# A change to a kernel

A Trainium2 kernel in raw Bass. Each change is traced through the code before it is run; then its result is given, and at the end why.

## The inputs

From the reference program:

~~~python
kernel_name = 'mk_flamingo_gated_d2_seqx_r4_f0cb65'
~~~

The reference program's inputs, by name, type and shape:

~~~text
x: float32 [16, 100, 256]
ctx_1024: float32 [16, 361, 256]
mask_Bx1xSxS2_bk1: bool [16, 1, 100, 361]
g_xattn: float32 [2]
g_ffn: float32 [2]
L0_xattn_Wq: float32 [256, 256]
L0_xattn_bq: float32 [256]
L0_xattn_Wk: float32 [256, 256]
L0_xattn_bk: float32 [256]
L0_xattn_Wv: float32 [256, 256]
L0_xattn_bv: float32 [256]
L0_xattn_Wo: float32 [256, 256]
L0_xattn_bo: float32 [256]
L0_ffn_W_gate_router: float32 [256, 8]
L0_ffn_expert_bias: float32 [8]
L0_ffn_Wg: float32 [8, 256, 192]
L0_ffn_Wu: float32 [8, 256, 192]
L0_ffn_Wd: float32 [8, 192, 256]
L0_ffn_Wg_s: float32 [256, 192]
L0_ffn_Wu_s: float32 [256, 192]
L0_ffn_Wd_s: float32 [192, 256]
L1_xattn_W_q: float32 [256, 256]
L1_xattn_W_k: float32 [256, 256]
L1_xattn_W_v: float32 [256, 256]
L1_xattn_W_o: float32 [256, 256]
L1_xattn_b_o: float32 [256]
L1_ffn_gate_W: float32 [8, 256]
L1_ffn_gate_b: float32 [8]
L1_ffn_wi_W: float32 [1024, 256]
L1_ffn_wi_b: float32 [1024]
L1_ffn_wo_W: float32 [256, 1024]
L1_ffn_wo_b: float32 [256]
L1_ffn_lora_A: float32 [8, 4, 256]
L1_ffn_lora_B: float32 [8, 1024, 4]
~~~

## The kernel

This version passes the check below. Parts that the changes do not touch are left out, as marked.

~~~python
import concourse.bass as bass
from concourse import mybir
from contextlib import ExitStack
F32 = mybir.dt.float32
BF16 = mybir.dt.bfloat16
U8 = mybir.dt.uint8
U32 = mybir.dt.uint32
ALU = mybir.AluOpType
ACT = mybir.ActivationFunctionType
AX = mybir.AxisListType
B, S, S2, D, H = 16, 100, 361, 256, 16
HD = D // H
P = 128
KT = D // P
HH = H // KT
GB = 4
NG = B // GB
GT = GB * S
# ... lines 19 to 22 left out
E, F = 8, 192
FTOT = F + E * F
NFT0 = -(-F // P) + E * F // P
E1, R1, F1 = 8, 4, 1024
NFT1 = F1 // P
EPS = 1e-5
ROUTE_EPS = 1e-20
MASKED = -1e15
SCALE = float(HD) ** -0.5
KPART = [0, 0, 0, 1, 1, 2]
QPART = [0, 1, 2, 0, 1, 0]
NST = len(KPART)
# ... lines 35 to 37 left out
def build(nc, io, out):
    ctx = ExitStack()
    with ctx:
        def sb(name, shape, dt=F32):
            return ctx.enter_context(nc.sbuf_tensor(name, shape, dt))
        def sem(name):
            return ctx.enter_context(nc.semaphore(name))
        def dram(name, shape, dt):
            return nc.dram_tensor(name, shape, dt, kind="Internal").ap()
        ps = ctx.enter_context(nc.psum_tensor("ps", [P, 8, 512], F32))
        x_sb = sb("x_sb", [S, B, D])
        ident = sb("ident", [P, P])
        iota8 = sb("iota8", [S, E])
        w_attn = [{n: sb(f"w{n}{l}", [P, KT, D]) for n in "qkvo"} for l in range(2)]
        bq4 = [sb(f"bq4_{l}", [P, KT]) for l in range(2)]
        bk = [sb(f"bk_{l}", [P, KT]) for l in range(2)]
        bv_b = sb("bv_b", [S, D])
        bo_b = [sb(f"bo_b{l}", [S, D]) for l in range(2)]
        gates = sb("gates", [P, 4])
        stat = sb("stat", [S, B, 6])
        mean_var = sb("mean_var", [S, B, 2])
        var_eps = sb("var_eps", [S, B])
        rstd = sb("rstd", [S, B])
        neg_half = sb("neg_half", [S, B])
        xn = sb("xn", [S, GB, D])
        xT = sb("xT", [P, KT, B * S])
# ... lines 64 to 78 stand in the diff
        sa = [{n: sem(f"a{l}_{n}") for n in AN} for l in range(2)]
        AD = ("ctx", "kst", "mload")
        sd = [{n: [sem(f"a{l}_{n}{p}") for p in range(2)] for n in AD} for l in range(2)]
        for l in range(2):
            sd[l]["kload"] = [[sem(f"a{l}_kload{half}{p}") for p in range(2)] for half in range(2)]
        s0 = {n: sem(f"f0_{n}") for n in ("lgT", "lg_copied", "lg", "sc", "rt", "wT", "wT_copied", "w_stored", "w_bc",
                                          "g", "u", "silu", "gu", "h", "y", "y_copied", "yT", "x")}
        s1 = {n: sem(f"f1_{n}") for n in ("lgT", "lg_copied", "lg", "rt", "rT", "rT_copied", "h_ready", "h", "y",
# ... lines 87 to 108 stand in the diff
        mp = asb("mp", [H, MROWS, S], BF16)
        masku = [asb(f"masku{p}", [S, S2], U8) for p in range(2)]
        maskTu = [asb(f"maskTu{p}", [P, NKT, S], U8) for p in range(2)]
        biasq = [asb(f"biasq{p}", [S, S2], BF16) for p in range(2)]
        biasT = [asb(f"biasT{p}", [P, NKT, S], BF16) for p in range(2)]
        ident_bf = asb("ident_bf", [P, P], BF16)
# ... lines 115 to 120 left out
        Wr = asb("Wr", [P, KT, E])
        ebias = asb("ebias", [S, E])
        Wg = asb("Wg", [P, KT, FTOT])
        Wu = asb("Wu", [P, KT, FTOT])
        Wd = asb("Wd", [P, NFT0, D])
# ... lines 126 to 131 left out
        oh = asb("oh", [S, 2, B, E])
        wsel = asb("wsel", [S, B, E])
        wsum = asb("wsum", [S, B])
# ... lines 135 to 143 stand in the diff
        wib = asb("wib", [P, NFT1])
        woT = Wu[:, :, :].rearrange("p k f -> p (k f)")[:, 0:NFT1 * D].rearrange("p (t n) -> p t n", t=NFT1)
        wob = asb("wob", [P, KT])
        BT = asb("BT", [E1 * R1, F1])
# ... lines 148 to 152 left out
        def tile_rows0(i):
            return F - P if i == 1 else P
        def scaled(i):
# ... lines 156 to 172 stand in the diff
                    sp.wait_ge(a["v_ready"], START + 2 * (n - 1))
                    sp.sem_inc(s_held, 1)
                    if l == 0:
                        sp.wait_ge(a["biasT"], START + n - 1)
# ... lines 177 to 190 left out
            def stack_load(l, n, p, idx, half, fresh):
# ... lines 192 to 195 left out
                if not fresh:
                    sp.wait_ge(a["sT"], START + NKT * NHG * (n - 2) + NKT * NHG // 2 * (half + 1))
                    sp.sem_inc(s_held, 1)
                c = slice(half * HH * S2, (half + 1) * HH * S2)
                sp.dma_start(KS[p][0:SROWS, c],
                             scr_k[p].rearrange("j k (d h) n -> (j k d) (h n)", h=H)[:, c]).then_inc(d["kload"][half][p], 16)
# ... lines 202 to 214 stand in the diff
                    stack_load(l, b + 2, u, i + 1, 0, False)
                if has_ctx:
                    ctx_load(l, b + 3, 1 - u, False)
                if has_k:
                    stack_load(l, b + 2, u, i + 1, 1, False)
            def attn(l):
# ... lines 221 to 240 stand in the diff
            sp.wait_ge(s0["w_stored"], START + 16)
            with sp.Fori(0, NG) as g:
                sp.wait_ge(s0["h"], START + scaled(NFT0 - 1) * g)
                sp.sem_inc(s_held, 1)
                sp.dma_start(wbc[:, :, :], scr_w[:, bass.ds(g * GT, GT)].partition_broadcast(P)).then_inc(s0["w_bc"], 16)
            attn(1)
            with sp.Fori(0, NG) as g:
                sp.wait_ge(s1["x"], START + GB * (g + 1))
                sp.sem_inc(s_held, 1)
                sp.dma_start(out[bass.ds(g * GB, GB)].rearrange("b s d -> s b d"),
                             x_sb[:, bass.ds(g * GB, GB), :]).then_inc(s_out, 16)
            sp.wait_ge(s_out, 16 * NG)
        @block.gpsimd
        def _(pool):
# ... lines 255 to 266 stand in the diff
                pool.sem_inc(s_held, 1)
                if not fresh:
                    pool.wait_ge(a["max"], START + H * (n - 1))
                    pool.sem_inc(s_held, 1)
                nc.gpsimd.tensor_scalar(biasq[p][:, :], masku[p][:, :], MASKED, None, ALU.mult).then_inc(a["bias"], 1)
            def biasT_(n, p, fresh):
                a, d = sa[0], sd[0]
                if not fresh:
                    pool.wait_ge(a["sT"], START + 3 * NHG * (n - 1))
                    pool.sem_inc(s_held, 1)
                nc.gpsimd.tensor_scalar(biasT[p][:, :, :], maskTu[p][:, :, :], MASKED, None, ALU.mult).then_inc(a["biasT"], 1)
            def k3(l, n):
                a = sa[l]
# ... lines 280 to 291 stand in the diff
                        k3(l, n)
                        if l == 0:
                            bias(n, u, i + 1, False)
# ... lines 295 to 301 stand in the diff
                    pool.wait_ge(s0["gu"], START + NFT0 * g + i + 1)
                    pool.wait_ge(s0["y"], START + NFT0 * g + i - 1)
                    e = (i - 2) * P // F
# ... lines 305 to 309 left out
                    else:
                        half = F * (e + 1) - (i - 2) * P
                        nc.gpsimd.tensor_tensor(hh[i % 2][0:half, :], gu[i % 2][0:half, :], wbc[0:half, e, :],
                                                ALU.mult).then_inc(s0["h"], 1)
# ... lines 314 to 332 stand in the diff
            act.dma_start(gates[:, 0:2], io["g_xattn"].partition_broadcast(P)).then_inc(s_const, 16)
            act.dma_start(gates[:, 2:4], io["g_ffn"].partition_broadcast(P)).then_inc(s_const, 16)
            act.dma_start(iota8[:, :], io["iota8"].partition_broadcast(S)).then_inc(s_const, 16)
# ... lines 336 to 383 stand in the diff
                    act.wait_ge(d["kst"][stored[0]], 16 * NST * stored[1])
                act.wait_ge(a["k_ready"], START + KT * n + m + 1)
                nc.scalar.activation(kp[:, 0, m, :], ps[:, 4 + m, 0:S2], ACT.Identity, bias=bk[l][:, m:m + 1]).then_inc(a["k1"], 1)
            def k_second(l, n):
                a = sa[l]
                act.wait_ge(a["k_rest1"], START + KT * (n + 1))
                nc.scalar.activation(kp[:, 1, :, :], kr[:, :, :], ACT.Copy).then_inc(a["k2"], 1)
            def v_copy(l, n, p, part):
                a = sa[l]
                act.wait_ge(a["v_ready"], START + 2 * n + part + 1)
                if part == 0:
                    nc.scalar.activation(V1[p][:, 0:2, :, 0:HD],
                                         ps[:, 4, :].rearrange("p (t h e) -> p t h e", t=2, h=H), ACT.Copy).then_inc(a["v_copied"], 1)
                else:
                    nc.scalar.activation(V1[p][0:KROWS[2], 2, :, 0:HD],
                                         ps[0:KROWS[2], 5, 0:D].rearrange("p (h e) -> p h e", h=H), ACT.Copy).then_inc(a["v_copied"], 1)
# ... lines 400 to 420 left out
            def step(l, b, u, i, has_o, has_k, has_b):
# ... lines 422 to 429 left out
                if has_k:
# ... lines 431 to 449 stand in the diff
                step(l, 0, 0, 0, False, True, True)
                step(l, 1, 1, 0, True, True, True)
                with act.Fori(1, B // 2 - 1) as i:
# ... lines 453 to 456 left out
                copy_o(l, B - 1)
# ... lines 458 to 464 stand in the diff
            nc.scalar.activation(wT[:, :].rearrange("e (g n) -> e g n", g=NG), ps[0:E, 0:NG, 0:GT], ACT.Copy).then_inc(s0["wT_copied"], 1)
            with act.Fori(0, NG) as g:
                for i in range(NFT0):
                    rows = tile_rows0(i)
                    act.wait_ge(s0["g"], START + NFT0 * g + i + 1)
                    act.wait_ge(s0["gu"], START + NFT0 * g + max(i - 1, 0))
# ... lines 471 to 482 stand in the diff
                for i in range(NFT1):
                    act.wait_ge(s1["h_ready"], START + NFT1 * g + i + 1)
                    act.wait_ge(s1["y"], START + NFT1 * g + i + 1)
                    nc.scalar.activation(hh[i % 2][:, :], ps[:, i % 2, 0:GT], ACT.Relu, bias=wib[:, i:i + 1]).then_inc(s1["h"], 1)
                act.wait_ge(s1["y"], START + NFT1 * (g + 1) + 2)
                for k in range(KT):
                    nc.scalar.activation(yT[:, k, :], ps[:, 4 + k, 0:GT], ACT.Identity,
# ... lines 490 to 536 stand in the diff
                for t in range(B):
# ... lines 538 to 549 left out
            def route():
                r = s0["rt"]
                sh = [S, B, E]
# ... lines 553 to 583 left out
            def k_rest(l, n, m):
                a = sa[l]
                if m == 0:
                    dve.wait_ge(a["k3"], START + n)
                dve.wait_ge(a["k1"], START + KT * n + m + 1)
                nc.vector.scalar_tensor_tensor(kr[:, m, :], ps[:, 4 + m, 0:S2], bk[l][:, m:m + 1], kp[:, 0, m, :],
                                               ALU.add, ALU.subtract).then_inc(a["k_rest1"], 1)
# ... lines 591 to 629 left out
            def add_attention(l, b):
                a = sa[l]
                dve.wait_ge(a["wo"], START + b + 1)
                nc.vector.tensor_tensor(xb[:, :], ps[0:S, 7, D:2 * D], bo_b[l][:, :], ALU.add).then_inc(a["addb"], 1)
                dve.wait_ge(a["addb"], START + b + 1)
# ... lines 635 to 641 stand in the diff
                    divide(l, b - 1)
                if has_k:
                    k_rest(l, b + 2, 1)
# ... lines 645 to 650 left out
                if has_o:
                    stats(p, b - 1, sa[l]["x"], b)
                if has_b:
                    maxima(l, b + 1, 1 - u, 12, H)
# ... lines 655 to 666 stand in the diff
                    for u in range(2):
                        step(l, 2 * i + u, u, i, True, True, True)
                for b in (B - 2, B - 1):
# ... lines 670 to 687 stand in the diff
                    b = g * GB + t
                    dve.wait_ge(s["yT"], START + KT * g + t // 2 + 1)
                    nc.vector.scalar_tensor_tensor(x_sb[:, b, :], ps[0:S, 6 + t // 2, (t % 2) * D:(t % 2 + 1) * D],
                                                   gates[0:S, 2 + l:3 + l], x_sb[:, b, :],
# ... lines 692 to 698 stand in the diff
                    dve.wait_ge(s0["silu"], START + NFT0 * g + i + 1)
# ... lines 700 to 703 left out
                    else:
                        dve.wait_ge(s0["h"], START + scaled(NFT0 - 1) * g + scaled(max(i - 2, 1)))
                        dst = gu[i % 2]
# ... lines 707 to 752 stand in the diff
                    pe.wait_ge(d["ctx"][p], (48 if l == 0 else 16) * (idx + 1))
                if not isinstance(n, int) or n >= 2:
                    pe.wait_ge(a["v_copied"], START + 2 * (n - 2) + m + 1)
                elif n == 1:
                    pe.wait_ge(a["k_rest1"], START + m + 1)
                for k in range(KT):
                    x = mm(ps[:, 4 + m, 0:S2], w_attn[l]["k"][:, k, m * P:(m + 1) * P], cT[p][:, k, :],
                           start=k == 0, stop=k == KT - 1)
                x.then_inc(a["k_ready"], 1)
            def project_v(l, n, p, part, last_k):
                a = sa[l]
                pe.wait_ge(a["k_rest1"], START + KT * last_k + part + 1)
                for t in ((0, 1), (2,))[part]:
                    dst = ps[0:KROWS[t], 4 + t // 2, (t % 2) * D:(t % 2 + 1) * D]
                    for k in range(KT):
                        x = mm(dst, cT[p][:, k, t * P:t * P + KROWS[t]], w_attn[l]["v"][:, k, :],
                               start=k == 0, stop=k == KT - 1)
                x.then_inc(a["v_ready"], 1)
# ... lines 771 to 827 left out
            def step(l, b, u, i, has_o, has_k, has_b):
# ... lines 829 to 837 left out
                for hg in range(NHG):
# ... lines 839 to 846 left out
                    if hg == 0 and has_o:
                        turn_on(l, b - 1)
                    if hg > 0:
# ... lines 850 to 876 stand in the diff
                    for u in range(2):
# ... lines 878 to 883 left out
            def turn_y(s, g, copies):
                pe.wait_ge(s["y_copied"], START + copies * (g + 1))
                pe.wait_ge(s["x"], START + GB * g)
                for t in range(GB):
                    for k in range(KT):
                        x = nc.tensor.transpose(ps[0:S, 6 + t // 2, (t % 2) * D + k * P:(t % 2) * D + (k + 1) * P],
# ... lines 890 to 902 stand in the diff
            x.then_inc(s0["lg"], 1)
# ... lines 904 to 933 left out
            with pe.Fori(0, NG) as g:
# ... lines 935 to 937 left out
                        down0(i - 2, g)
# ... lines 939 to 949 stand in the diff
                if b % HH == HH - 1:
                    x.then_inc(s1["lg"], 1)
            pe.wait_ge(s1["rt"], START + 6)
# ... lines 953 to 982 left out
def kernel(**inputs):
# ... lines 984 to 1009 left out
    arrays, io = {}, {}
    for n, v in lay.items():
        v = np.ascontiguousarray(v)
        arrays[f"in_{n}"] = v
        io[n] = nc.dram_tensor(f"in_{n}", v.shape, mybir.dt.from_np(v.dtype), kind="ExternalInput").ap()
# ... lines 1015 to 1018 left out
~~~

## The check

Each version is built for the chip and then run in the instruction-level simulator with its race detector on. The run must end, and the outputs must be finite and agree with the reference within bounds. A version can fail by a data race, a semaphore race, a deadlock, NaN or inf, wrong values, a read of memory that it has not written, or a refusal by the build. The simulator fills memory that was never written with NaN and refuses most reads of bytes that still belong to an earlier tile.

## Change 1, to the kernel above

~~~diff
--- before.py
+++ after.py
@@ -64,15 +64,20 @@
         scr_q = dram("scr_q", [B, NST, KT, P, S], BF16)
         scr_k = dram("scr_k", [2, NST, KT, P, S2], BF16)
         scr_w = dram("scr_w", [E, B * S], F32)
+        s_started = sem("counts_started")
+        s_ident = sem("ident_loaded")
+        s_bias = sem("key_query_bias_loaded")
         s_const = sem("const_loaded")
         s_x = [sem(f"x_loaded{g}") for g in range(NG)]
-        s_wa = [sem(f"attn_weights{l}") for l in range(2)]
+        s_wa = [{n: sem(f"attn{l}_w{n}") for n in "kqvo"} for l in range(2)]
+        s_wq = [sem(f"wq_scaled{l}") for l in range(2)]
         s_wf = [sem(f"ffn_weights{l}") for l in range(2)]
         s_setup = sem("setup_vec")
         s_gates = sem("gates_ready")
-        NORMS = ["q0", "f0", "q1", "f1"]
-        sn = {p: {n: sem(f"{p}_{n}") for n in ("stat", "mv", "veps", "rstd", "xn", "xnT", "xT")} for p in NORMS}
-        sq = [{n: sem(f"q{l}_{n}") for n in ("ready", "f32", "split", "stored")} for l in range(2)]
+        Q0, F0, Q1, F1N = range(4)
+        sn = {n: sem(f"norm_{n}") for n in ("stat", "mv", "veps", "rstd", "xn", "xnT", "xT0", "xT1")}
+        sq = [{n: sem(f"q_{n}{u}") for n in ("ready", "q1", "rest1", "q2", "q3", "stored")} for u in range(2)]
+        JQ = NG // 2
         AN = ("k_ready", "k1", "k_rest1", "k2", "k3", "v_ready", "v_copied", "bias", "biasT", "s_ready", "max",
               "mT", "msplit", "sT", "exp", "pv", "o_copied", "oT", "rec", "on", "onv", "onT", "onT_copied", "wo",
               "addb", "x")
@@ -87,22 +92,26 @@
                                           "y_copied", "yT", "x")}
         s_out = sem("out_stored")
         GA = E1 * R1 + E1
+        PARTS_REST = 5 * KT * S2 // 2 + 5 * KT * GT - KT * B * S - 3 * KT * GT + 64
         with ExitStack() as parts:
             def psb(name, shape, dt=F32):
                 return parts.enter_context(nc.sbuf_tensor(name, shape, dt))
             kp = psb("kp", [P, 3, KT, S2], BF16)
             kr = psb("kr", [P, KT, S2])
-            qp = psb("qp", [P, 3, KT, GT], BF16)
+            qr = [psb(f"qr{u}", [P, KT, GT]) for u in range(2)]
+            qp = [psb(f"qp{u}", [P, 3, KT, GT], BF16) for u in range(2)]
         lgT = ctx.enter_context(nc.sbuf_tensor("lgT", [GA, B * S], F32))
         wrT = ctx.enter_context(nc.sbuf_tensor("wrT", [E1 * R1, B * S], F32))
+        gu = [ctx.enter_context(nc.sbuf_tensor(f"gu{p}", [P, GT], F32)) for p in range(2)]
+        hh = [ctx.enter_context(nc.sbuf_tensor(f"hh{p}", [P, GT], F32)) for p in range(2)]
+        yT = ctx.enter_context(nc.sbuf_tensor("yT", [P, KT, GT], F32))
+        parts_rest = ctx.enter_context(nc.sbuf_tensor("parts_rest", [P, PARTS_REST], F32))
         wT, rT = wrT[0:E, :], wrT[:, :]
         def asb(name, shape, dt=F32):
             return ctx.enter_context(nc.sbuf_tensor(name, shape, dt))
         cT = [asb(f"cT{p}", [P, KT, S2]) for p in range(2)]
         KS = [asb(f"KS{p}", [KSROWS, H * S2 + NKT * P - S2], BF16) for p in range(2)]
         QS = [asb(f"QS{p}", [KSROWS, H, S], BF16) for p in range(2)]
-        qf = asb("qf", [P, KT, GT])
-        qr = asb("qr", [P, KT, GT])
         V1 = [asb(f"V1_{p}", [P, NKT, H, HD + 1]) for p in range(2)]
         prob = asb("prob", [P, NKT, NHG, HQ * S])[:, :, :, :]
         mx = asb("mx", [S, H])
@@ -135,9 +144,6 @@
         wrec = asb("wrec", [S, B])
         wtok = asb("wtok", [S, B, E])
         sg = [asb(f"sg{p}", [P, GT]) for p in range(2)]
-        gu = [qr[:, p, :] for p in range(2)]
-        hh = [qf[:, p, :] for p in range(2)]
-        yT = asb("yT", [P, KT, GT])
         WgA = asb("WgA", [P, KT, GA])
         gb_b = asb("gb_b", [S, E1])
         wiT = Wg[:, :, 0:F1]
@@ -156,17 +162,14 @@
             return sum(1 + (t * P // F != (t * P + P - 1) // F) for t in range(i - 1))
         def tile_col0(i):
             return i * P if i < 2 else F + (i - 2) * P
-        NCONST = 16 * 12
+        NCONST = 16 * 9
         NSETUP = 8
         s_held = sem("held_waits")
         START = 1
-        COUNTED = [v for d in (*sn.values(), *sq, *sa, s0, s1) for v in d.values()]
+        COUNTED = [v for d in (sn, *sq, sa[0], s0, sa[1], s1) for v in d.values()]
         block = ctx.enter_context(nc.Block())
         @block.sync
         def _(sp):
-            for g in range(NG):
-                sp.dma_start(x_sb[:, g * GB:(g + 1) * GB, :],
-                             io["x"][g * GB:(g + 1) * GB].rearrange("b s d -> s b d")).then_inc(s_x[g], 16)
             def ctx_load(l, n, p, fresh):
                 a, d = sa[l], sd[l]
                 if not fresh:
@@ -202,13 +205,34 @@
                 c = slice(half * HH * S, (half + 1) * HH * S)
                 sp.dma_start(QS[p][0:SROWS].rearrange("r h n -> r (h n)")[:, c],
                              scr_q[n].rearrange("j k (d h) n -> (j k d) (h n)", h=H)[:, c]).then_inc(d["kload"][half][p], 16)
-            def q_store(l, g):
-                sp.wait_ge(sq[l]["split"], START + 4 * (g + 1))
+            def q_store(l, g, u, j):
+                q = sq[u]
+                sp.wait_ge(q["q3"], START + l * JQ + j + 1)
                 sp.sem_inc(s_held, 1)
-                for j in range(NST):
+                for r in range(NST):
                     for k in range(KT):
-                        sp.dma_start(scr_q[bass.ds(g * GB, GB), j, k].rearrange("b p n -> p b n"),
-                                     qp[:, QPART[j], k, :].rearrange("p (b n) -> p b n", b=GB)).then_inc(sq[l]["stored"], 16)
+                        sp.dma_start(scr_q[bass.ds(g * GB, GB), r, k].rearrange("b p n -> p b n"),
+                                     qp[u][:, QPART[r], k, :].rearrange("p (b n) -> p b n", b=GB)).then_inc(q["stored"], 16)
+            def x_load():
+                for g in range(NG):
+                    sp.dma_start(x_sb[:, g * GB:(g + 1) * GB, :],
+                                 io["x"][g * GB:(g + 1) * GB].rearrange("b s d -> s b d")).then_inc(s_x[g], 16)
+            def later_weights():
+                sp.dma_start(Wr[:, :, :], io["L0_ffn_W_gate_router"].rearrange("(k p) e -> p k e", p=P)).then_inc(s_wf[0], 16)
+                for w, sh, ro in ((Wg, "L0_ffn_Wg_s", "L0_ffn_Wg"), (Wu, "L0_ffn_Wu_s", "L0_ffn_Wu")):
+                    sp.dma_start(w[:, :, 0:F], io[sh].rearrange("(k p) f -> p k f", p=P)).then_inc(s_wf[0], 16)
+                    for k in range(KT):
+                        sp.dma_start(w[:, k, F:FTOT].rearrange("p (e f) -> p e f", e=E),
+                                     io[ro][:, k * P:(k + 1) * P].rearrange("e p f -> p e f")).then_inc(s_wf[0], 16)
+                sp.dma_start(Wd[:, 0, :], io["L0_ffn_Wd_s"][0:P]).then_inc(s_wf[0], 16)
+                sp.dma_start(Wd[0:F - P, 1, :], io["L0_ffn_Wd_s"][P:F]).then_inc(s_wf[0], 16)
+                sp.dma_start(Wd[:, 2:, :], io["L0_ffn_Wd"].rearrange("e f d -> (e f) d").rearrange("(t p) d -> p t d", p=P)).then_inc(s_wf[0], 16)
+                for n in "kqvo":
+                    sp.dma_start(w_attn[1][n][:, :, :], io[f"L1_xattn_W_{n}"].rearrange("(k p) n -> p k n", p=P)).then_inc(s_wa[1][n], 16)
+                sp.dma_start(WgA[:, :, 0:E1 * R1], io["loraAT"].rearrange("(k p) n -> p k n", p=P)).then_inc(s_wf[1], 16)
+                sp.dma_start(WgA[:, :, E1 * R1:GA], io["gateT"].rearrange("(k p) n -> p k n", p=P)).then_inc(s_wf[1], 16)
+                sp.dma_start(wib[:, :], io["L1_ffn_wi_b"]).then_inc(s_wf[1], 16)
+                sp.dma_start(BT[:, :], io["loraBT"]).then_inc(s_wf[1], 16)
             def step(l, b, u, i, has_ctx, has_k):
                 if has_k:
                     k_store(l, b + 2, u, i + 1)
@@ -221,20 +245,33 @@
                 if l == 1:
                     sp.wait_ge(sa[0]["x"], START + B)
                 ctx_load(l, 0, 0, True)
+                if l == 0:
+                    x_load()
                 ctx_load(l, 1, 1, True)
-                with sp.Fori(0, NG) as g:
-                    q_store(l, g)
-                sp.wait_ge(sq[l]["stored"], START + 16 * NST * KT * NG)
+                if l == 0:
+                    sp.wait_ge(s_started, 1)
+                    sp.wait_ge(s_setup, NSETUP)
                 for n in range(2):
                     k_store(l, n, n, 0)
+                q_store(l, 0, 0, 0)
+                sp.wait_ge(sq[0]["stored"], START + 16 * NST * KT * (l * JQ + 1))
+                for n in range(2):
                     for half in range(2):
                         stack_load(l, n, n, 0, half, True)
+                q_store(l, 1, 1, 0)
+                with sp.Fori(1, NG // 2) as j:
+                    for u in range(2):
+                        q_store(l, 2 * j + u, u, j)
+                for u in range(2):
+                    sp.wait_ge(sq[u]["stored"], START + 16 * NST * KT * JQ * (l + 1))
                 ctx_load(l, 2, 0, False)
                 with sp.Fori(0, B // 2 - 2) as i:
                     for u in range(2):
                         step(l, 2 * i + u, u, i, True, True)
                 for b in range(B - 4, B - 2):
                     step(l, b, b % 2, b // 2, b + 3 < B, True)
+                if l == 0:
+                    later_weights()
             attn(0)
             sp.wait_ge(s0["wT_copied"], START + 1)
             sp.dma_start(scr_w, wT[:, :]).then_inc(s0["w_stored"], 16)
@@ -255,12 +292,16 @@
             nc.gpsimd.memset(neg_half[:, :], -0.5).then_inc(s_setup, 1)
             for c in COUNTED:
                 pool.sem_inc(c, START)
+            pool.sem_inc(s_started, 1)
+            for p in range(2):
+                nc.gpsimd.memset(KS[p][:, :], 1.0).then_inc(s_setup, 1)
+                nc.gpsimd.memset(V1[p][:, :, :, :], 1.0).then_inc(s_setup, 1)
+            pool.wait_ge(s_setup, NSETUP)
             def norm(p):
-                pool.wait_ge(sn[p]["mv"], START + B)
-                nc.gpsimd.tensor_scalar(var_eps[:, :], mean_var[:, :, 1], EPS, None, ALU.add).then_inc(sn[p]["veps"], 1)
-                pool.wait_ge(sn[p]["veps"], START + 1)
-                pool.wait_ge(s_setup, NSETUP)
-                nc.gpsimd.tensor_tensor(rstd[:, :], var_eps[:, :], neg_half[:, :], ALU.pow).then_inc(sn[p]["rstd"], 1)
+                pool.wait_ge(sn["mv"], START + B * (p + 1))
+                nc.gpsimd.tensor_scalar(var_eps[:, :], mean_var[:, :, 1], EPS, None, ALU.add).then_inc(sn["veps"], 1)
+                pool.wait_ge(sn["veps"], START + p + 1)
+                nc.gpsimd.tensor_tensor(rstd[:, :], var_eps[:, :], neg_half[:, :], ALU.pow).then_inc(sn["rstd"], 1)
             def bias(n, p, idx, fresh):
                 a, d = sa[0], sd[0]
                 pool.wait_ge(d["ctx"][p], 48 * (idx + 1))
@@ -280,12 +321,20 @@
                 pool.wait_ge(a["k2"], START + n + 1)
                 nc.gpsimd.tensor_tensor(kp[:, 2, :, :], kr[:, :, :], kp[:, 1, :, :], ALU.subtract).then_inc(a["k3"], 1)
             def attn(l):
-                norm(NORMS[2 * l])
-                for n in range(2):
-                    if l == 0:
-                        bias(n, n, 0, True)
-                        biasT_(n, n, True)
-                    k3(l, n)
+                k3(l, 0)
+                norm(2 * l)
+                k3(l, 1)
+                if l == 0:
+                    bias(0, 0, 0, True)
+                with pool.Fori(0, NG // 2) as j:
+                    for u in range(2):
+                        q = sq[u]
+                        pool.wait_ge(q["q2"], START + l * JQ + j + 1)
+                        nc.gpsimd.tensor_tensor(qp[u][:, 2, :, :], qr[u][:, :, :], qp[u][:, 1, :, :], ALU.subtract).then_inc(q["q3"], 1)
+                if l == 0:
+                    biasT_(0, 0, True)
+                    bias(1, 1, 0, True)
+                    biasT_(1, 1, True)
                 with pool.Fori(0, B // 2 - 1) as i:
                     for u in range(2):
                         n = 2 * i + u + 2
@@ -295,7 +344,7 @@
                             biasT_(n, u, False)
             attn(0)
             pool.wait_ge(sa[0]["x"], START + B)
-            norm("f0")
+            norm(F0)
             with pool.Fori(0, NG) as g:
                 pool.wait_ge(s0["w_bc"], START + 16 * (g + 1))
                 for i in range(2, NFT0):
@@ -314,19 +363,19 @@
                         pool.wait_ge(s0["h"], START + own + 1)
                         nc.gpsimd.tensor_tensor(hh[i % 2][half:P, :], gu[i % 2][half:P, :], wbc[half:P, e + 1, :],
                                                 ALU.mult).then_inc(s0["h"], 1)
-            pool.wait_ge(s0["x"], START + B)
             attn(1)
             pool.wait_ge(sa[1]["x"], START + B)
-            norm("f1")
+            norm(F1N)
         @block.scalar
         def _(act):
-            act.dma_start(ident[:, :], io["ident"]).then_inc(s_const, 16)
-            act.dma_start(w_attn[0]["k"][:, :, :], io["L0_xattn_Wk"].rearrange("(k p) n -> p k n", p=P)).then_inc(s_wa[0], 16)
-            act.dma_start(w_attn[0]["q"][:, :, :], io["L0_xattn_Wq"].rearrange("(k p) n -> p k n", p=P)).then_inc(s_wa[0], 16)
-            act.dma_start(bq4[0][:, :], io["L0_xattn_bq"]).then_inc(s_const, 16)
-            act.dma_start(bk[0][:, :], io["L0_xattn_bk"]).then_inc(s_const, 16)
-            act.dma_start(w_attn[0]["v"][:, :, :], io["L0_xattn_Wv"].rearrange("(k p) n -> p k n", p=P)).then_inc(s_wa[0], 16)
-            act.dma_start(w_attn[0]["o"][:, :, :], io["L0_xattn_Wo"].rearrange("(k p) n -> p k n", p=P)).then_inc(s_wa[0], 16)
+            w0 = [w_attn[0][n] for n in "kqvo"]
+            act.dma_start(w0[0][:, :, :], io["L0_xattn_Wk"].rearrange("(k p) n -> p k n", p=P)).then_inc(s_wa[0]["k"], 16)
+            act.dma_start(bk[0][:, :], io["L0_xattn_bk"]).then_inc(s_bias, 16)
+            act.dma_start(bq4[0][:, :], io["L0_xattn_bq"]).then_inc(s_bias, 16)
+            act.dma_start(ident[:, :], io["ident"]).then_inc(s_ident, 16)
+            act.dma_start(w0[1][:, :, :], io["L0_xattn_Wq"].rearrange("(k p) n -> p k n", p=P)).then_inc(s_wa[0]["q"], 16)
+            act.dma_start(w0[2][:, :, :], io["L0_xattn_Wv"].rearrange("(k p) n -> p k n", p=P)).then_inc(s_wa[0]["v"], 16)
+            act.dma_start(w0[3][:, :, :], io["L0_xattn_Wo"].rearrange("(k p) n -> p k n", p=P)).then_inc(s_wa[0]["o"], 16)
             act.dma_start(bv_b[:, :], io["L0_xattn_bv"].partition_broadcast(S)).then_inc(s_const, 16)
             act.dma_start(bo_b[0][:, :], io["L0_xattn_bo"].partition_broadcast(S)).then_inc(s_const, 16)
             act.dma_start(bo_b[1][:, :], io["L1_xattn_b_o"].partition_broadcast(S)).then_inc(s_const, 16)
@@ -336,48 +385,36 @@
             act.dma_start(ebias[:, :], io["L0_ffn_expert_bias"].partition_broadcast(S)).then_inc(s_const, 16)
             act.dma_start(gb_b[:, :], io["L1_ffn_gate_b"].partition_broadcast(S)).then_inc(s_const, 16)
             act.dma_start(wob[:, :], io["L1_ffn_wo_b"]).then_inc(s_const, 16)
-            act.dma_start(Wr[:, :, :], io["L0_ffn_W_gate_router"].rearrange("(k p) e -> p k e", p=P)).then_inc(s_wf[0], 16)
-            for w, sh, ro in ((Wg, "L0_ffn_Wg_s", "L0_ffn_Wg"), (Wu, "L0_ffn_Wu_s", "L0_ffn_Wu")):
-                act.dma_start(w[:, :, 0:F], io[sh].rearrange("(k p) f -> p k f", p=P)).then_inc(s_wf[0], 16)
-                for k in range(KT):
-                    act.dma_start(w[:, k, F:FTOT].rearrange("p (e f) -> p e f", e=E),
-                                  io[ro][:, k * P:(k + 1) * P].rearrange("e p f -> p e f")).then_inc(s_wf[0], 16)
-            act.dma_start(Wd[:, 0, :], io["L0_ffn_Wd_s"][0:P]).then_inc(s_wf[0], 16)
-            act.dma_start(Wd[0:F - P, 1, :], io["L0_ffn_Wd_s"][P:F]).then_inc(s_wf[0], 16)
-            act.dma_start(Wd[:, 2:, :], io["L0_ffn_Wd"].rearrange("e f d -> (e f) d").rearrange("(t p) d -> p t d", p=P)).then_inc(s_wf[0], 16)
-            for n, key in (("k", "W_k"), ("q", "W_q"), ("v", "W_v"), ("o", "W_o")):
-                act.dma_start(w_attn[1][n][:, :, :], io[f"L1_xattn_{key}"].rearrange("(k p) n -> p k n", p=P)).then_inc(s_wa[1], 16)
-            act.dma_start(WgA[:, :, 0:E1 * R1], io["loraAT"].rearrange("(k p) n -> p k n", p=P)).then_inc(s_wf[1], 16)
-            act.dma_start(WgA[:, :, E1 * R1:GA], io["gateT"].rearrange("(k p) n -> p k n", p=P)).then_inc(s_wf[1], 16)
-            act.dma_start(wib[:, :], io["L1_ffn_wi_b"]).then_inc(s_wf[1], 16)
-            act.dma_start(BT[:, :], io["loraBT"]).then_inc(s_wf[1], 16)
-            act.wait_ge(s_const, NCONST)
-            nc.scalar.activation(gates[:, :], gates[:, :], ACT.Tanh).then_inc(s_gates, 1)
-            nc.scalar.activation(bq4[0][:, :], bq4[0][:, :], ACT.Copy, scale=SCALE).then_inc(s_gates, 1)
-            nc.scalar.activation(ident_bf[:, :], ident[:, :], ACT.Copy).then_inc(s_gates, 1)
-            act.wait_ge(s_setup, NSETUP)
-            act.wait_ge(s_gates, 3)
-            def norm(p, more):
+            act.wait_ge(s_started, 1)
+            act.wait_ge(s_bias, 32)
+            def norm(p):
                 with act.Fori(0, NG // 2) as j:
                     for u in range(2):
                         g = 2 * j + u
-                        act.wait_ge(sn[p]["xnT"], START + GB * (g + 1))
+                        act.wait_ge(sn["xnT"], START + GB + B * p + GB * (g + 1))
                         nc.scalar.activation(xT[:, :, bass.ds(g * GT, GT)], ps[:, 2 * u:2 * u + KT, 0:GT],
-                                             ACT.Copy).then_inc(sn[p]["xT"], 1)
-                        more(g, u)
-            def copy_q(l):
-                def run(g, u):
-                    act.wait_ge(sq[l]["split"], START + 4 * g)
-                    for k in range(KT):
-                        act.wait_ge(sq[l]["ready"], START + KT * g + k + 1)
-                        nc.scalar.activation(qf[:, k, :], ps[:, 4 + k, 0:GT], ACT.Identity, scale=SCALE,
-                                             bias=bq4[l][:, k:k + 1]).then_inc(sq[l]["f32"], 1)
-                return run
+                                             ACT.Copy).then_inc(sn[f"xT{u}"], 1)
+            def scale_q(l):
+                act.wait_ge(s_wa[l]["q"], 16)
+                nc.scalar.activation(w_attn[l]["q"][:, :, :], w_attn[l]["q"][:, :, :], ACT.Copy, scale=SCALE).then_inc(s_wq[l], 1)
+                if l == 0:
+                    nc.scalar.activation(bq4[0][:, :], bq4[0][:, :], ACT.Copy, scale=SCALE).then_inc(s_wq[l], 1)
+                    act.wait_ge(s_wq[l], 2)
+            def split_q(l):
+                with act.Fori(0, NG // 2) as j:
+                    for u in range(2):
+                        q = sq[u]
+                        act.wait_ge(q["stored"], START + 16 * NST * KT * (l * JQ + j))
+                        for m in range(KT):
+                            act.wait_ge(q["ready"], START + KT * (l * JQ + j) + m + 1)
+                            nc.scalar.activation(qp[u][:, 0, m, :], ps[:, 2 * u + m, 0:GT], ACT.Identity,
+                                                 bias=bq4[l][:, m:m + 1]).then_inc(q["q1"], 1)
+                        act.wait_ge(q["rest1"], START + KT * (l * JQ + j + 1))
+                        nc.scalar.activation(qp[u][:, 1, :, :], qr[u][:, :, :], ACT.Copy).then_inc(q["q2"], 1)
             def copy_logits(s, n):
-                def run(g, u):
+                for g in range(NG):
                     act.wait_ge(s["lgT"], START + g + 1)
-                    nc.scalar.activation(lgT[0:n, bass.ds(g * GT, GT)], ps[0:n, 4 + u, 0:GT], ACT.Copy).then_inc(s["lg_copied"], 1)
-                return run
+                    nc.scalar.activation(lgT[0:n, g * GT:(g + 1) * GT], ps[0:n, 4 + g, 0:GT], ACT.Copy).then_inc(s["lg_copied"], 1)
             def k_first(l, n, m, stored):
                 a, d = sa[l], sd[l]
                 if m == 0 and stored is not None:
@@ -431,19 +468,30 @@
                     k_second(l, b + 2)
                 exps(l, b, 1)
                 if has_b:
-                    v_copy(l, b + 1, 1 - u, 0)
+                    for part in range(2):
+                        v_copy(l, b + 1, 1 - u, part)
                 exps(l, b, 2)
-                if has_b:
-                    v_copy(l, b + 1, 1 - u, 1)
                 exps(l, b, 3)
                 if has_b:
                     max_load(l, b + 1, 1 - u)
             def attn(l):
-                norm(NORMS[2 * l], copy_q(l))
-                for n in range(2):
-                    for m in range(KT):
-                        k_first(l, n, m, (0, 1) if n else None)
-                    k_second(l, n)
+                if l == 1:
+                    act.wait_ge(s0["w_stored"], START + 16)
+                for m in range(KT):
+                    k_first(l, 0, m, None)
+                scale_q(l)
+                k_second(l, 0)
+                norm(2 * l)
+                for m in range(KT):
+                    k_first(l, 1, m, (0, 1))
+                k_second(l, 1)
+                split_q(l)
+                if l == 0:
+                    act.wait_ge(s_ident, 16)
+                    nc.scalar.activation(ident_bf[:, :], ident[:, :], ACT.Copy).then_inc(s_gates, 1)
+                    act.wait_ge(s_const, NCONST)
+                    nc.scalar.activation(gates[:, :], gates[:, :], ACT.Tanh).then_inc(s_gates, 1)
+                    act.wait_ge(s_setup, NSETUP)
                 for part in range(2):
                     v_copy(l, 0, 0, part)
                 max_load(l, 0, 0)
@@ -458,7 +506,8 @@
                 copy_on(l, B - 1)
             attn(0)
             act.wait_ge(sa[0]["x"], START + B)
-            norm("f0", copy_logits(s0, E))
+            norm(F0)
+            copy_logits(s0, E)
             act.wait_ge(s0["lg"], START + 1)
             nc.scalar.activation(sc[:, :, :], ps[0:S, 6, 0:B * E], ACT.Sigmoid).then_inc(s0["sc"], 1)
             act.wait_ge(s0["wT"], START + 1)
@@ -471,12 +520,12 @@
                     nc.scalar.activation(sg[i % 2][0:rows, :], ps[0:rows, i % 2, 0:GT], ACT.Silu).then_inc(s0["silu"], 1)
                 act.wait_ge(s0["y"], START + NFT0 * (g + 1))
                 nc.scalar.activation(yT[:, :, :], ps[:, 4:4 + KT, 0:GT], ACT.Copy).then_inc(s0["y_copied"], 1)
-            act.wait_ge(s0["x"], START + B)
             act.dma_start(wiT[:, :, :], io["wiT"].rearrange("(k p) n -> p k n", p=P)).then_inc(s_wf[1], 16)
             act.dma_start(woT[:, :, :], io["woT"].rearrange("(t p) n -> p t n", p=P)).then_inc(s_wf[1], 16)
             attn(1)
             act.wait_ge(sa[1]["x"], START + B)
-            norm("f1", copy_logits(s1, GA))
+            norm(F1N)
+            copy_logits(s1, GA)
             act.wait_ge(s1["rT"], START + 1)
             nc.scalar.activation(rT[:, :].rearrange("e (g n) -> e g n", g=NG), ps[0:E1 * R1, 0:NG, 0:GT], ACT.Copy).then_inc(s1["rT_copied"], 1)
             with act.Fori(0, NG) as g:
@@ -490,47 +539,34 @@
                                          bias=wob[:, k:k + 1]).then_inc(s1["y_copied"], 1)
         @block.vector
         def _(dve):
-            for p in range(2):
-                nc.vector.memset(KS[p][:, :], 1.0).then_inc(s_setup, 1)
-                nc.vector.memset(V1[p][:, :, :, :], 1.0).then_inc(s_setup, 1)
             nc.vector.memset(bq4[1][:, :], 0.0).then_inc(s_setup, 1)
             nc.vector.memset(bk[1][:, :], 0.0).then_inc(s_setup, 1)
             nc.vector.memset(ps[:, 6, :], 0.0).then_inc(s_setup, 1)
             def stats(p, b, done, count):
-                n = sn[p]
                 dve.wait_ge(done, START + count)
                 dve.sem_inc(s_held, 1)
-                nc.vector.bn_stats(stat[:, b, :], x_sb[:, b, :]).then_inc(n["stat"], 1)
+                nc.vector.bn_stats(stat[:, b, :], x_sb[:, b, :]).then_inc(sn["stat"], 1)
             def stats_end(p):
-                n = sn[p]
-                dve.wait_ge(n["stat"], START + B)
+                dve.wait_ge(sn["stat"], START + B * (p + 1))
                 for b in range(B):
-                    nc.vector.bn_aggr(mean_var[:, b, :], stat[:, b, :]).then_inc(n["mv"], 1)
-            def norm(p, more):
-                n = sn[p]
-                dve.wait_ge(n["rstd"], START + 1)
+                    nc.vector.bn_aggr(mean_var[:, b, :], stat[:, b, :]).then_inc(sn["mv"], 1)
+            def norm(p):
+                dve.wait_ge(sn["rstd"], START + p + 1)
+                with dve.Fori(0, NG) as g:
+                    for t in range(GB):
+                        b = g * GB + t
+                        dve.wait_ge(sn["xnT"], START + B * p + b + 1)
+                        nc.vector.tensor_scalar(xn[:, t, :], x_sb[:, b, :], mean_var[:, bass.ds(b, 1), 0], rstd[:, bass.ds(b, 1)],
+                                                ALU.subtract, ALU.mult).then_inc(sn["xn"], 1)
+            def split_q(l):
                 with dve.Fori(0, NG // 2) as j:
                     for u in range(2):
-                        g = 2 * j + u
-                        dve.wait_ge(n["xnT"], START + GB * g)
-                        for t in range(GB):
-                            b = g * GB + t
-                            nc.vector.tensor_scalar(xn[:, t, :], x_sb[:, b, :], mean_var[:, bass.ds(b, 1), 0], rstd[:, bass.ds(b, 1)],
-                                                    ALU.subtract, ALU.mult).then_inc(n["xn"], 1)
-                        more(g, u)
-            def split_q(l):
-                def run(g, u):
-                    q = sq[l]
-                    dve.wait_ge(q["f32"], START + KT * (g + 1))
-                    dve.wait_ge(q["stored"], START + 16 * NST * KT * g)
-                    nc.vector.tensor_copy(qp[:, 0, :, :], qf[:, :, :]).then_inc(q["split"], 1)
-                    dve.wait_ge(q["split"], START + 4 * g + 1)
-                    nc.vector.tensor_tensor(qr[:, :, :], qf[:, :, :], qp[:, 0, :, :], ALU.subtract).then_inc(q["split"], 1)
-                    dve.wait_ge(q["split"], START + 4 * g + 2)
-                    nc.vector.tensor_copy(qp[:, 1, :, :], qr[:, :, :]).then_inc(q["split"], 1)
-                    dve.wait_ge(q["split"], START + 4 * g + 3)
-                    nc.vector.tensor_tensor(qp[:, 2, :, :], qr[:, :, :], qp[:, 1, :, :], ALU.subtract).then_inc(q["split"], 1)
-                return run
+                        q = sq[u]
+                        dve.wait_ge(q["q3"], START + l * JQ + j)
+                        for m in range(KT):
+                            dve.wait_ge(q["q1"], START + KT * (l * JQ + j) + m + 1)
+                            nc.vector.scalar_tensor_tensor(qr[u][:, m, :], ps[:, 2 * u + m, 0:GT], bq4[l][:, m:m + 1], qp[u][:, 0, m, :],
+                                                           ALU.add, ALU.subtract).then_inc(q["rest1"], 1)
             def pick(r, n):
                 sh = [S, B, E]
                 dve.wait_ge(r, START + 1)
@@ -635,7 +671,7 @@
                 nc.vector.scalar_tensor_tensor(x_sb[:, b, :], xb[:, :], gates[0:S, l:l + 1], x_sb[:, b, :],
                                                ALU.mult, ALU.add).then_inc(a["x"], 1)
             def step(l, b, u, i, has_o, has_k, has_b):
-                p = NORMS[2 * l + 1]
+                p = 2 * l + 1
                 if has_k:
                     k_rest(l, b + 2, 0)
                 if has_o:
@@ -655,12 +691,17 @@
                 if has_b:
                     split_max(l, b + 1, (u, i + 1))
             def attn(l):
-                norm(NORMS[2 * l], split_q(l))
-                for n in range(2):
-                    for m in range(KT):
-                        k_rest(l, n, m)
+                for m in range(KT):
+                    k_rest(l, 0, m)
+                norm(2 * l)
+                for m in range(KT):
+                    k_rest(l, 1, m)
+                split_q(l)
                 maxima(l, 0, 0, 0, H)
                 split_max(l, 0, None)
+                if l == 0:
+                    dve.wait_ge(s_const, NCONST)
+                    dve.wait_ge(s_gates, 2)
                 step(l, 0, 0, 0, False, True, True)
                 step(l, 1, 1, 0, True, True, True)
                 with dve.Fori(1, B // 2 - 1) as i:
@@ -670,18 +711,17 @@
                     step(l, b, b % 2, b // 2, True, False, b + 1 < B)
                 divide(l, B - 1)
                 add_attention(l, B - 1)
-                stats(NORMS[2 * l + 1], B - 1, sa[l]["x"], B)
-                stats_end(NORMS[2 * l + 1])
-            dve.wait_ge(s_const, NCONST)
+                stats(2 * l + 1, B - 1, sa[l]["x"], B)
+                stats_end(2 * l + 1)
+            dve.wait_ge(s_started, 1)
             for g in range(NG):
                 dve.wait_ge(s_x[g], 16)
                 for t in range(GB):
-                    x = nc.vector.bn_stats(stat[:, g * GB + t, :], x_sb[:, g * GB + t, :]).then_inc(sn["q0"]["stat"], 1)
-            stats_end("q0")
-            dve.wait_ge(s_gates, 3)
+                    x = nc.vector.bn_stats(stat[:, g * GB + t, :], x_sb[:, g * GB + t, :]).then_inc(sn["stat"], 1)
+            stats_end(Q0)
             attn(0)
             dve.wait_ge(sa[0]["x"], START + B)
-            norm("f0", lambda g, u: None)
+            norm(F0)
             route()
             def residual(s, l, g):
                 for t in range(GB):
@@ -692,7 +732,7 @@
                                                    ALU.mult, ALU.add).then_inc(s["x"], 1)
                 if l == 0:
                     for t in range(GB):
-                        stats("q1", g * GB + t, s["x"], g * GB + t + 1)
+                        stats(Q1, g * GB + t, s["x"], g * GB + t + 1)
             with dve.Fori(0, NG) as g:
                 for i in range(NFT0):
                     rows = tile_rows0(i)
@@ -707,46 +747,47 @@
                     nc.vector.tensor_tensor(dst[0:rows, :], ps[0:rows, 2 + i % 2, 0:GT], sg[i % 2][0:rows, :],
                                             ALU.mult).then_inc(s0["gu"], 1)
                 residual(s0, 0, g)
-            stats_end("q1")
+            stats_end(Q1)
             dve.wait_ge(s0["x"], START + B)
             attn(1)
             dve.wait_ge(sa[1]["x"], START + B)
-            norm("f1", lambda g, u: None)
+            norm(F1N)
             choose()
             with dve.Fori(0, NG) as g:
                 residual(s1, 1, g)
         @block.tensor
         def _(pe):
             mm = nc.tensor.matmul
-            def norm(p, more):
-                n = sn[p]
+            def norm(p):
+                if p == Q0:
+                    pe.sem_inc(sn["xnT"], GB)
                 with pe.Fori(0, NG // 2) as j:
                     for u in range(2):
                         g = 2 * j + u
-                        pe.wait_ge(n["xT"], START + g)
+                        pe.wait_ge(sn[f"xT{u}"], START + JQ * p + j)
                         for t in range(GB):
-                            pe.wait_ge(n["xn"], START + GB * g + t + 1)
+                            pe.wait_ge(sn["xn"], START + B * p + GB * g + t + 1)
                             for k in range(KT):
                                 x = nc.tensor.transpose(ps[:, 2 * u + k, t * S:(t + 1) * S], xn[:, t, k * P:(k + 1) * P], ident[0:S, 0:S])
-                            x.then_inc(n["xnT"], 1)
-                        pe.wait_ge(n["xT"], START + g + 1)
-                        more(g, u)
+                            x.then_inc(sn["xnT"], 1)
+            def normed(p):
+                for u in range(2):
+                    pe.wait_ge(sn[f"xT{u}"], START + JQ * (p + 1))
             def project_q(l):
-                def run(g, u):
-                    pe.wait_ge(sq[l]["f32"], START + KT * g)
-                    for m in range(KT):
-                        for k in range(KT):
-                            x = mm(ps[:, 4 + m, 0:GT], w_attn[l]["q"][:, k, m * P:(m + 1) * P], xT[:, k, bass.ds(g * GT, GT)],
-                                   start=k == 0, stop=k == KT - 1)
-                        x.then_inc(sq[l]["ready"], 1)
-                return run
+                with pe.Fori(0, NG // 2) as j:
+                    for u in range(2):
+                        q = sq[u]
+                        pe.wait_ge(q["rest1"], START + KT * (l * JQ + j))
+                        for m in range(KT):
+                            for k in range(KT):
+                                x = mm(ps[:, 2 * u + m, 0:GT], w_attn[l]["q"][:, k, m * P:(m + 1) * P],
+                                       xT[:, k, bass.ds((2 * j + u) * GT, GT)], start=k == 0, stop=k == KT - 1)
+                            x.then_inc(q["ready"], 1)
             def logits(s, w, n):
-                def run(g, u):
-                    pe.wait_ge(s["lg_copied"], START + g)
+                for g in range(NG):
                     for k in range(KT):
-                        x = mm(ps[0:n, 4 + u, 0:GT], w[:, k, :], xT[:, k, bass.ds(g * GT, GT)], start=k == 0, stop=k == KT - 1)
+                        x = mm(ps[0:n, 4 + g, 0:GT], w[:, k, :], xT[:, k, g * GT:(g + 1) * GT], start=k == 0, stop=k == KT - 1)
                     x.then_inc(s["lgT"], 1)
-                return run
             def project_k(l, n, p, idx, m):
                 a, d = sa[l], sd[l]
                 if m == 0:
@@ -850,27 +891,38 @@
                         weigh(l, b, u, hg - 1)
                     if hg == 1 and has_o:
                         project_o(l, b - 1)
-                    if hg in (1, 2) and has_b:
-                        project_v(l, b + 1, 1 - u, hg - 1, b + 2 if has_k else B - 1)
+                    if hg == 1 and has_b:
+                        for part in range(2):
+                            project_v(l, b + 1, 1 - u, part, b + 2 if has_k else B - 1)
                 weigh(l, b, u, NHG - 1)
                 if has_b:
                     turn_max(l, b + 1, b)
             def attn(l):
-                pe.wait_ge(s_wa[l], 16 * 4)
-                norm(NORMS[2 * l], project_q(l))
-                pe.wait_ge(sq[l]["f32"], START + KT * NG)
+                pe.wait_ge(s_wa[l]["k"], 16)
+                for m in range(KT):
+                    project_k(l, 0, 0, 0, m)
+                norm(2 * l)
+                for m in range(KT):
+                    project_k(l, 1, 1, 0, m)
+                pe.wait_ge(s_wq[l], 1)
+                normed(2 * l)
+                project_q(l)
+                pe.wait_ge(s_wa[l]["v"], 16)
+                pe.wait_ge(s_wa[l]["o"], 16)
+                for part in range(2):
+                    project_v(l, 0, 0, part, 1)
+                for u in range(2):
+                    pe.wait_ge(sq[u]["rest1"], START + KT * JQ * (l + 1))
                 pe.sem_inc(sa[l]["exp"], 2)
                 pe.sem_inc(sa[l]["pv"], NHG)
-                for n in range(2):
-                    for m in range(KT):
-                        project_k(l, n, n, 0, m)
-                for part in range(2):
-                    project_v(l, 0, 0, part, 1)
                 for half in range(2):
                     pe.wait_ge(sd[l]["kload"][half][0], 32)
                 for h in range(H):
                     score(l, 0, 0, h)
                 turn_max(l, 0, None)
+                if l == 0:
+                    pe.wait_ge(s_setup, NSETUP)
+                    pe.wait_ge(s_gates, 1)
                 step(l, 0, 0, 0, False, True, True)
                 step(l, 1, 1, 0, True, True, True)
                 with pe.Fori(1, B // 2 - 1) as i:
@@ -890,13 +942,14 @@
                                                 yT[:, k, t * S:(t + 1) * S], ident[:, :])
                     if t % 2:
                         x.then_inc(s["yT"], 1)
-            pe.wait_ge(s_const, NCONST)
-            pe.wait_ge(s_setup, NSETUP)
-            pe.wait_ge(s_gates, 3)
+            pe.wait_ge(s_started, 1)
+            pe.wait_ge(s_ident, 16)
             attn(0)
             pe.wait_ge(sa[0]["x"], START + B)
             pe.wait_ge(s_wf[0], 16 * 10)
-            norm("f0", logits(s0, Wr, E))
+            norm(F0)
+            normed(F0)
+            logits(s0, Wr, E)
             pe.wait_ge(s0["lg_copied"], START + NG)
             for b in range(B):
                 x = nc.tensor.transpose(ps[0:S, 6, b * E:(b + 1) * E], lgT[0:E, b * S:(b + 1) * S], ident[0:E, 0:E])
@@ -939,11 +992,12 @@
                 down0(NFT0 - 2, g)
                 down0(NFT0 - 1, g)
                 turn_y(s0, g, 1)
-            pe.wait_ge(s0["x"], START + B)
             attn(1)
             pe.wait_ge(sa[1]["x"], START + B)
             pe.wait_ge(s_wf[1], 16 * 6)
-            norm("f1", logits(s1, WgA, GA))
+            norm(F1N)
+            normed(F1N)
+            logits(s1, WgA, GA)
             pe.wait_ge(s1["lg_copied"], START + NG)
             for b in range(B):
                 x = nc.tensor.transpose(ps[0:S, 6 + b // HH, (b % HH) * GA:(b % HH + 1) * GA], lgT[:, b * S:(b + 1) * S], ident[0:GA, 0:GA])
~~~

### Trace

1. Hunks in order.
- Semaphores: adds `s_started`, `s_ident`, `s_bias`, per-weight `s_wa`, `s_wq`; `sn` becomes one set for four norms, `sq` one set per group parity; `JQ` = 2.
- Memory: `qr`, `qp` doubled in `parts`; `gu`, `hh`, `yT`, `parts_rest` now overlay them; `qf` goes.
- `NCONST` 12 to 9; `COUNTED` rebuilt.
- sync: x load moved, `q_store` per parity, `later_weights`, K stores before Q stores.
- gpsimd: takes KS/V1 memsets; k3 around norm; q3 loop; drops the `s0["x"]` wait.
- scalar: scaled Wq, `split_q`, static `copy_logits`, both `v_copy` parts together.
- vector and tensor: the same reorder; `project_q` in banks 0-3, logits in 4-7, both `project_v` parts at hg 1.

2. Counts. `s_const`: bv, bo0, bo1, two gates, iota8, ebias, gb_b, wob make 9, equal to `16 * 9`. `s_setup`: neg_half, two KS, two V1 on gpsimd, and bq4[1], bk[1], bank 6 on vector, make 8 = `NSETUP`. `s_wf[0]`: 1 + 6 + 3 = 10, matching `16 * 10`. `s_wf[1]`: 4 on sync plus wiT, woT make 6.

3. Start values. Can an increment land before `pool.sem_inc(c, START)`? Scalar, vector and tensor each begin counted work after `wait_ge(s_started, 1)`. Sync waits on it before `k_store`; earlier sync loads use `sd` and `s_x`, which are not in `COUNTED`. Gpsimd adds `s_started` last.

4. `xnT` handshake. Tensor adds GB=4 once, in Q0. Vector waits `START + B*p + b + 1`, so transposes done >= 16p+b-3. For b=0, p=0 the +4 suffices. For b=4, one transpose is done, so slot 0 is free. For b=15, 12 are done, freeing slot 3. For p=1, b=0, 13 are needed: token 12, the last in slot 0. Scalar waits `START+4+16p+4(g+1)`, all tokens of group g. Nothing else increments `xnT` in between, because the transposes wait on `xn`, which follows.

5. Banks 0-3. Norm group g writes 2u, 2u+1 after `xT{u}` >= START+2p+j, the evacuation two groups back. `project_q` follows `normed`, which waits both at START+2(p+1). Its trip j waits `rest1` at START+2(2l+j), so the earlier vector read is done, and that read waited `q1`. The last `rest1`, START+4(l+1), is waited before the scores. ACT on bank 2u+1 and DVE on bank 2u differ in bank, which the Trainium skill's PSUM page requires.

6. Q split. Does `qp[u]` get overwritten under its store? Scalar waits `stored` at START+192(2l+j): j=0, l=0 gives START; j=1 gives START+192; l=1, j=0 gives START+384, all from finished stores. `qr[u]` is rewritten after `q3` START+2l+j. Only one batch of 12 DMAs per semaphore is in flight. Sync waits the first batch before fresh stack loads of images 0 and 1, both in group 0, and all batches before images 2 on.

7. Scaling. `psum*SCALE + bq` becomes `Wq*SCALE`; bq4[0] was already scaled. Tensor waits `s_wq` >= 1; the first increment is the weight's, and the Trainium skill calls ScalarE strict FIFO. Vector reads bq4 after `q1`, which follows scalar's wait for 2. bq4[1] is zero.

8. Overlay, bytes per partition: kp 0-4332, kr to 7220, qr to 13620, qp to 23220. New: lgT to 6400, wrT 12800, gu 16000, hh 19200, yT 22400. `PARTS_REST` = 1805+4000-3200-2400+64 = 269 floats, to 23476, which covers the old region with 256 bytes over.

9. Does layer 1 write there too early, given the removed `s0["x"]` waits? kp and kr cover lgT and wrT's front; scalar waits `w_stored` START+16, and the lgT transposes ended at `lg`. kr waits `k1`, which follows. qp covers gu, hh, yT; scalar waits `ready`, set by tensor after `turn_y`. Matmuls complete in program order by the TensorE page. qr1 touches gu[0] after `q1`. Gpsimd's k3 waits `k2`. All ordered.

10. Other jobs of the removed waits. wiT and woT overwrite Wg and Wu: scalar has waited `y` for the last tile, behind every gate and up matmul. Tensor's first layer-1 matmuls use banks 4, 5, emptied before `y_copied`, which `turn_y` waited. Banks 6, 7 come after norm, which waits `xn` from vector after its own `s0["x"]` wait.

11. Deadlock at the head. Sync `k_store(0)` needs k3(0): tensor K, scalar k1, vector rest, scalar k2, gpsimd. Vector reaches the rest after x loads, issued before sync's waits. Scalar `k_first(1)` waits the store of image 0, already issued. Gpsimd's q3 loop needs only scalar and vector, ahead of `maxima`. Layer 1 repeats this once sync passes its w_bc loop. No cycle appears.

12. Setup reads. Fresh KS loads follow sync's `s_setup` wait, hence the KS memsets; tensor inherits that through `kload`, including the bank 6 memset. Scalar waits `s_setup` before `v_copy`. `ident_bf` is waited by `s_gates` >= 1 only after score and `turn_max`. Is it read there? The body of `score` is left out. `bias` frees biasq on `max`, while biasT is freed on `sT`, which suggests vector adds biasq; not proved.

13. `project_v` part 1 at hg 1 waits k_rest of image b+2, m=1. Vector runs that after `divide(b-1)`, fed by `turn_o` before the hg loop. Scalar takes both `v_copy` parts after `exps(1)`, and `weigh(1)` comes later on tensor. Where `project_k` m=1 sits is left out; scalar puts both k_first before `exps(1)`, consistent with an early place.

14. Logits in banks 4-7: tensor has waited `sa["x"]` START+B, and `lg_copied` START+4 precedes the transposes into bank 6. lgT lands on kp and kr: kp's stores were waited through the stack loads, and they follow `k3`, the last reader of kr.

15. Later weights had been loaded with no wait at the start, so they share no bytes with attention; their readers wait `s_wf` or `s_wa[1]`. Space: region 12800 to 23476, less 9600 for qf, qr, yT: about 1.1 KB more; the total cannot be formed.

16. Weighing: no printed line yields a fault. The riskiest new access is layer 1 writing kp/kr/qp over the FFN buffers, closed by `act.wait_ge(s0["w_stored"], START + 16)` and the `ready` chain. What remains open is the unseen `score` reading `ident_bf`, the place of `project_k`, and the space total. A pass is forecast.

Verdict before the run: it passes the check (chance of passing: 77 in 100).

### Result

The version passed the check.

## Why change 1 passed

A near version failed with a data race:

~~~text
RaceCondition: Single-core race (core 0)
WRITE(qp1) without proper synchronization with prior op READ(cT0) which is PE instruction #57, but this WRITE is only synchronized with PE instructions through #48.
Prior Instruction I-4366 :  PE Matmult wait:S[a0_k_rest1]>=4 out=[dt.float32@ps_set+2048:[[4096, 128], [1, 256]]] in=[dt.float32@wv0_set:[[512, 128], [1, 256]], dt.float32@cT0_set:[[722, 128], [1, 128]]] start_tensor_calc=True stop_tensor_calc=False tile_size=(128, 128) tile_position=(0, 0) 
[cut]
~~~

From that version to this one:

~~~diff
--- before.py
+++ after.py
@@ -93,5 +93,5 @@
         s_out = sem("out_stored")
         GA = E1 * R1 + E1
-        PARTS_REST = 5 * KT * S2 // 2 + 5 * KT * GT - KT * B * S - 3 * KT * GT
+        PARTS_REST = 5 * KT * S2 // 2 + 5 * KT * GT - KT * B * S - 3 * KT * GT + 64
         with ExitStack() as parts:
             def psb(name, shape, dt=F32):
~~~

The easiest place to break was the memory plan. `kp`, `kr`, `qr` and `qp` sit in `parts`; `lgT`, `wrT`, `gu`, `hh`, `yT` and `parts_rest` are then laid over the same bytes, and `cT` comes next. `parts_rest` must therefore push `cT0` beyond the last byte of `qp1`.

The line that does so is `PARTS_REST = ... + 64`. Without `+ 64` the plain sums agree exactly: 4332 + 2888 + 6400 + 9600 = 23220 bytes, and 22400 + 820 = 23220. Yet the near version raced between `qp1` and `cT0`, so these tensors shared bytes. Likely the allocator rounds up: `kp` (4332) and `kr` (2888) are not multiples of 32, while the tensors over them, apart from `parts_rest`, are. That rounding rule is not printed.

The message's matmul reads `cT0` from its first element, waits for `a0_k_rest1` >= 4 and writes bank 4: it is in `project_v(l, 0, 0, part, 1)`. The clashing write is likely gpsimd's to `qp[u][:, 2, :, :]`, the tail of `qp1`; it follows `project_q` through `q2`, but nothing makes it wait for `project_v`. With 64 more floats the buffers no longer meet, and no such order is needed.

The rule that decides it, that a write by one engine over bytes that another engine reads needs an order, comes from the message.

On a chip. No chip run of this version is shown, and a pass in the simulator leaves that open.

The trace in hindsight. Step 8 decided the right place: it compared the two layouts and found the spare space. Its false words are "256 bytes over" and, likely, the ends after `kp`: "kr to 7220, qr to 13620, qp to 23220". Those are unpadded sums; on them the near version would fit exactly at 23220, but it overlapped. The real spare is likely smaller than 256, since the old side grows more by rounding. Step 16 ranked the layer 1 writes over the FFN buffers as riskiest and missed that `cT0`, just beyond `parts_rest`, was the closer call.

The other recounts hold, among them 192 per stored batch and 8 for `NSETUP`. The pass settles, for the simulator, the doubts left open over `ident_bf`, `project_k` and the space total. Steps 12 and 13 rested partly on left-out lines. Step 11's "needs only scalar and vector" is too narrow: through `ready` the q3 loop also needs tensor, and from its second trip, through scalar's wait for `stored`, it needs sync; no cycle follows from either.

To carry over. When new buffers are laid over a released group by matching byte totals, compare the allocator's real, possibly rounded, ends: an exact match of plain sums can still let the next tensor (here `cT0`) overlap the last old one (`qp1`).
